# A change to a kernel

A Trainium2 kernel in raw Bass for eight cores. Each change is traced through the code before it is run; then its result is given, and at the end why.

## The inputs

From the reference program:

~~~python
kernel_name = 'mk_conv_attn_hybrid_d2_conv_nchw96_83e6d9'
~~~

The reference program's inputs, by name, type and shape, before any split over the cores:

~~~text
x: float32 [8, 96, 56, 56]
L0_conv_w_qkv: float32 [288, 96]
L0_conv_b_qkv: float32 [288]
L0_conv_w_dm: float32 [49, 64, 7, 7]
L0_conv_b_dm: float32 [49]
L0_conv_bias_table: float32 [49, 3]
L0_conv_w_proj: float32 [96, 96]
L0_conv_b_proj: float32 [96]
L1_attn_Wqkv: float32 [96, 288]
L1_attn_bqkv: float32 [288]
L1_attn_Wff: float32 [96, 96]
L1_attn_bff: float32 [96]
L1_ffn_W1: float32 [384, 96]
L1_ffn_b1: float32 [384]
L1_ffn_W2: float32 [96, 384]
L1_ffn_b2: float32 [96]
~~~

## The kernel

This version passes the check below. Parts that the changes do not touch are left out, as marked.

~~~python
import concourse.bass as bass
from concourse import mybir
from contextlib import ExitStack
F32, F32R, BF16 = mybir.dt.float32, mybir.dt.float32r, mybir.dt.bfloat16
F16, F8 = mybir.dt.float16, mybir.dt.float8e5
ALU = mybir.AluOpType
ACT = mybir.ActivationFunctionType
AX = mybir.AxisListType
CORES = 8
C, H, W = 96, 56, 56
N = H * W
NH, HD, WIN = 3, 32, 7
NO = WIN * WIN
PAD = WIN // 2
HP, WP = H + 2 * PAD, W + 2 * PAD
CA = C + 1
ROWS2 = H // 2
ROWP = HP // 2
NP = 7
TILES = 15
PN = ROWP * TILES
XN = HP * TILES
MN = ROWS2 * (W // 4)
YT = 4
ZERO, HALF, TWO, MTWO, ONE, MONE, INF = range(NP)
GROUPS = (2, 2, 2, 2, 2, 2, 1)
GSCALE = (-1.0 / 2, 32.0 / 45, 1.0 / 36, -1.0 / 60, -1.0 / 3, 1.0 / 9, 1.0)
XF_OPS = 12
XF_READY = (3, 2, 5, 6, 9, 10, 12)
XF_FREE = (2, 4, 6, 7)
COMB_READY = {HALF: 5, TWO: 10, MTWO: 12, ONE: 17, MONE: 19}
RAW = ((0, 8), (8, 16), (16, 24), (24, 31))
KH = 2 * HD
WSLOTS = 8
KDVE = (MTWO, MONE, INF)
KACT = (ZERO, HALF, TWO, ONE)
LAST_EV = 8
LAST_LG = 3
T = 4
TAPS_OF = {"P": (0, 4), "Q": (4, 3), "R": (7, 4)}
XT = 11
QK_ROWS = ((0, 9), (9, 8))
T = 4
QW = T + WIN - 1
NQ = QW * QW
NB1 = W // T
NB = NB1 * NB1
HB = NB // 2
UNITS = NH * 4
SEG, LEAD = 131, 30
NCH = 7
CP = N // NCH
CB = NB // NCH
SR = CP // W + 2 * PAD
VR = 6
QUADS = NB // 4
ZG = 4
ZSUB = [(0, 2), (2, 4), (4, 6), (6, 7)]
STRIPS = 5
PT = CP // 4
LH, LD = 6, 16
FF = 3
CHAIN = 4
NW = 16
AV = (("value_sum", 0, 0), ("windows", 0, 2), ("windows", 0, 3), ("project", 1), ("tok_split", 2),
      ("value_sum", 0, 1), ("tok_n", 2), ("residual", 1), ("windows", -1, 0), ("value_sum", 0, 2), ("tok_t", 1),
      ("value_sum", 0, 3), ("windows", -1, 1), ("gram", 2))
ONCE = {0: [("soft_max", UNITS - 2)], 1: [("soft_exp", UNITS - 2)], 2: [("probs", UNITS - 2)],
        3: [("soft_max", UNITS - 1)], 4: [("soft_exp", UNITS - 1), ("strip", 5)], 6: [("probs", UNITS - 1)],
        8: [("strip", 6)]}
SLOT = (("ln2_n", 1), ("attn", 0), ("hidden", 2, 0), ("ln2", 0), ("q_bf16", 1), ("hidden", 2, 1),
        ("hidden", 2, 2), ("ffn_out", 3), ("xq", 1), ("ffn_bias", 3))
def group_of_quad(q):
    return q // 7 * ZG + (q % 7) // 2
def order():
    out = [("single", ZERO), ("w", ZERO)] + [("raw", 0, n) for n in range(4)] + [("comb", HALF), ("xf", 0, 0), ("qk", 0, 0)]
    out += [("w", HALF), ("qk", 0, 1)]
    early = {(0, 0): [("comb", TWO), ("xf", 0, 1)], (0, 1): [("comb", MTWO)], (0, 2): [("comb", ONE)],
             (0, 3): [("comb", MONE)], (0, 5): [("xf", 1, 0)], (0, 6): [("xf", 1, 1)],
             (1, 5): [("xf", 2, 1)]}
    late = {(0, 1): [("xf", 0, 2)], (0, 2): [("xf", 0, 3), ("bias",), ("single", INF)], (0, 3): [("raw", 1, 0), ("raw", 1, 1)],
            (0, 4): [("raw", 1, 2), ("raw", 1, 3)], (0, 6): [("xf", 1, 2)], (1, 0): [("xf", 1, 3)],
            (1, 2): [("raw", 2, 0), ("raw", 2, 1)], (1, 3): [("raw", 2, 2), ("raw", 2, 3)], (1, 4): [("xf", 2, 0)],
            (1, 6): [("xf", 2, 2)], (2, 0): [("xf", 2, 3)], (2, 4): [("strip", 0), ("strip", 1)]}
    prep = 0
    for h in range(NH):
        for k in range(NP):
            out.append(("conv", h, k, 0))
            out += early.get((h, k), [])
            if h or k:
                out.append(("evac", h - (k == 0), (k - 1) % NP))
            if h and k < 4:
                out.append(("soft_max", 4 * h - 4 + k))
            if GROUPS[k] == 2:
                out.append(("conv", h, k, 1))
            ahead = NP * h + k + 2
            if h == 0 and k + 2 < NP:
                out.append(("w", k + 2))
            if ahead < NP * NH:
                out.append(("qk", *divmod(ahead, NP)))
            out += late.get((h, k), [])
            if h and k < 4:
                out.append(("soft_exp", 4 * h - 4 + k))
            if h and 1 <= k < 5:
                out.append(("probs", 4 * h - 5 + k))
            if h == 1 and k == 0:
                out.append(("quantise",))
            elif h and prep < 11:
                out.append(("prep", prep))
                prep += 1
            if h == NH - 1 and k == 6:
                out.append(("windows", 0))
    out += [("evac", NH - 1, INF)]
    out += [("strip", t) for t in range(2, 5)]
    g = UNITS - 4
    out += [("soft_max", g), ("soft_max", g + 1), ("windows", 1), ("soft_exp", g), ("probs", g), ("windows", 2), ("windows", 3),
            ("soft_exp", g + 1), ("probs", g + 1)]
    for k in range(NCH + 2):
        for what, behind, *m in AV:
            t = k - behind
            if 0 <= t < NCH:
                if what == "windows":
                    out += [("windows", t * 7 + q) for q in range(*ZSUB[m[0]]) if t * 7 + q >= 4]
                elif what == "value_sum":
                    out += [("value_sum", t * ZG + m[0])] + ONCE.get(t * ZG + m[0], [])
                else:
                    out.append((what, t, *m))
    out.append(("gram_sum",))
    out += [("chain", c) for c in range(CHAIN)]
    for k in range(NCH + 3):
        for what, behind, *m in SLOT:
            if what == "attn":
                out += [("attn", t) for t in (range(2) if k == 0 else (k + 1,)) if t < NCH]
            elif 0 <= k - behind < NCH:
                out.append((what, k - behind, *m))
    return out
ORDER = order()
def build(nc, x_d, w_qkv, b_qkv, w_dm, b_dm, table, w_proj, b_proj, wqkv1, bqkv1, wff, bff,
          w1, b1, w2, b2, out_d):
    ctx = ExitStack()
    with ctx:
        def sb(name, shape, dt=F32):
            return ctx.enter_context(nc.sbuf_tensor(name, shape, dt))
        x_img = x_d.rearrange("b c h w -> (b c) (h w)")
        out_img = out_d.rearrange("b c h w -> (b c) (h w)")
        PS = [ctx.enter_context(nc.psum_tensor(f"bank{b}", [128, 512], F32)) for b in range(8)]
        conv_ps = (PS[0], PS[1])
        raw_ps = (PS[2], PS[5])
        wt_ps = (PS[3], PS[4])
        pt_ps = PS[4]
        prep_ps = PS[7]
        win_ps, z_ps = (PS[2], PS[1], PS[0]), PS[6:8]
        proj_ps, tok1_ps, gram_ps = PS[5], PS[3], PS[4]
        tok_t_ps = PS[5]
        token_ps, attn_ps = (PS[3], PS[0]), (PS[6], PS[7])
        hid_ps, y_ps = (PS[5], PS[4], PS[1]), PS[2]
        ident = sb("ident", [128, 128])
        identb = sb("identb", [128, 128], BF16)
        x1 = sb("x1", [C, N])
        xp = sb("xp", [CA, HP * WP])
        ws = sb("ws", [128, 1576])
        lg = sb("lg", [2 * NO, T, MN])
        ev = sb("ev", [2 * NO, 7, MN])
        ex = sb("ex", [HB, 2, 8, NO])
        exw = sb("exw", [HB, 4, T * (SEG + 1)])
        ah = sb("ah", [128, NB, NH * T * T], F16)
        al = sb("al", [128, NB, NH * T * T], F16)
        gst = sb("gst", [C, NCH, 6]); gmv = sb("gmv", [C, 2]); gdv = sb("gdv", [C, 4])
        tst = sb("tst", [PT, 2, 4, 6]); tmv = sb("tmv", [PT, 2, 4, 2]); trs = sb("trs", [PT, 2, 4])
        mx = sb("mx", [HB, 2, 8]); sm = sb("sm", [HB, 2, 8]); rs = sb("rs", [HB, 8])
        mhalf = sb("mhalf", [128, 4])
        wqk = sb("wqk", [CA, NH, 2 * HD])
        wv = sb("wv", [C, CA])
        wpt = sb("wpt", [C, C])
        ph = sb("ph", [CA, NH, C])
        bo = sb("bo", [2 * NO, NH]); bdm = sb("bdm", [2 * NO, 1])
        bp = sb("bp", [C, 1])
        gmat = sb("gmat", [C, C])
        wa = sb("wa", [CA, 3 * C])
        wqt = sb("wqt", [C, CA])
        wf = sb("wf", [C, C])
        bfr = sb("bfr", [CA, C])
        mask = sb("mask", [C, C])
        m_m = sb("m_m", [CA, C])
        w1t = sb("w1t", [C, FF * 128], BF16)
        w2t = sb("w2t", [128, FF, C], BF16)
        b1q = sb("b1q", [128, FF]); b2q = sb("b2q", [C, 1])
        with ExitStack() as conv_ctx:
            dx = conv_ctx.enter_context(nc.sbuf_tensor("dx", [128, 6, PN], F32))
            gx = conv_ctx.enter_context(nc.sbuf_tensor("gx", [128, 4, PN], F32))
            rx = conv_ctx.enter_context(nc.sbuf_tensor("rx", [128, 2, PN], F32))
            pl = conv_ctx.enter_context(nc.sbuf_tensor("pl", [128, NP, PN], F32))
            qkh, qkl = (conv_ctx.enter_context(nc.sbuf_tensor(n, [128, NP, PN], F32R)) for n in ("qkh", "qkl"))
            wch, wcl = (conv_ctx.enter_context(nc.sbuf_tensor(n, [128, 2 * NP - 1, YT * 2 * NO], F32R))
                        for n in ("wch", "wcl"))
        vh = sb("vh", [NQ, VR, 4, 128], F16)
        vl = sb("vl", [NQ, VR, 4, 128], F16)
        strips = [sb(f"strip{t}", [CA, NB1 * SR * QW]) for t in range(STRIPS)]
        assert 2 * VR * 4 * 128 * 2 + 2 * NB1 * SR * QW * 4 <= (6 + 4 + 2 + NP) * PN * 4
        z_sb = sb("z_sb", [CA, 2, CB * NH * T * T])
        zx = sb("zx", [128, N])
        xo = sb("xo", [C, 2, CP])
        tok = sb("tok", [PT, 2, 4, CA])
        thl = sb("thl", [PT, 2, 4, 2, 128], F16)
        q8 = sb("q8", [PT, 4, C], F8)
        qb = sb("qb", [PT, 4, C], BF16)
        h16 = sb("h16", [128, 2, CP], F16)
# ... lines 208 to 232 left out
        names = """
         x_in0 x_in1 w_dm_in w_qk_in w_in const_ok dm_pad_ok wqk_pe wqk_ok wt_pe wch_ok wcl_ok one_ok comb_ok
         quant_ok quant_ok2 prep_pe prep_ok bias_ok
         gst_ok gn_st gn_mm gn_mean gn_var gn_var2 geps_ok gn_rs xn_ok xb_ok raw_mm raw_ok xf_ok
         qk_hi qk_lo conv_ok ev_act ev_free ev_ok lg_ok
# ... lines 238 to 243 left out
        S = {n: ctx.enter_context(nc.semaphore(n)) for n in names.split()}
        (x_in0, x_in1, w_dm_in, w_qk_in, w_in, const_ok, dm_pad_ok, wqk_pe, wqk_ok, wt_pe, wch_ok, wcl_ok, one_ok, comb_ok,
         quant_ok, quant_ok2, prep_pe, prep_ok, bias_ok,
         gst_ok, gn_st, gn_mm, gn_mean, gn_var, gn_var2, geps_ok, gn_rs, xn_ok, xb_ok, raw_mm, raw_ok, xf_ok,
         qk_hi, qk_lo, conv_ok, ev_act, ev_free, ev_ok, lg_ok,
# ... lines 249 to 256 left out
        N_CONST_GN, N_CONST_QK, N_CONST, N_WIN, N_ALL = 3, 9, 15, 17, 20
        xp_v = xp[:, :].rearrange("p (r c) -> p r c", c=WP)
        x1_rows = x1[:, :].rearrange("p (r c) -> p r c", c=W)
        XN_ROWS = ((0, 32), (32, H))
        def product(h, k):
            return NP * h + k
        def raw_bank(n):
            return raw_ps[n % 2]
        def conv_bank(gg):
            return conv_ps[gg % 2][0:2 * NO, 0:MN]
        def weight(k, grp):
            return 2 * k + grp
        def tap(x):
            return s_raw.rearrange("p (c y x) -> p y c x", y=WIN, x=WIN)[:, :, :, x]
        def mix(n):
            return s_mix[0:NO, n, :, :]
        def combined(k, grp):
            return s_w[0:NO, weight(k, grp) % WSLOTS, KH:KH * (WIN + 1)].rearrange("p (y c) -> p y c", c=KH)
        def wt_bank(k, grp):
            return wt_ps[weight(k, grp) % 2][:, 0:YT * 2 * NO]
        def diagonal(slot, vy):
            flat = exw[:, slot * 2 + vy, 0:T * (SEG + 1)]
            return flat.rearrange("p (x s) -> p x s", s=SEG + 1)[:, :, LEAD:LEAD + WIN * QW]\
                .rearrange("p x (i j) -> p x i j", j=QW)[:, :, :, 0:WIN]
        def unit(g):
            return g // 2 % 2, g // 4, g % 2
        def lt_bank(g):
            return PS[6] if g % 2 and g < UNITS - 2 else PS[3]
        def lg_v(g, x):
            half, h, a = unit(g)
            return lg[:, x, (2 * a + half) * HB:(2 * a + half + 1) * HB]
        def probs_v(t, g, vy):
            half, h, a = unit(g)
            n0 = h * T * T + (2 * a + vy) * T
            return t[0:NQ, half * HB:(half + 1) * HB, n0:n0 + T]
        def probs_bank(g, vy):
            return lt_bank(g) if vy else pt_ps
        def probs_ps(g, vy):
            return probs_bank(g, vy)[0:NQ, 0:T * HB].rearrange("p (b x) -> p b x", x=T)
        def win_v(q):
            return win_ps[q % 3][0:NQ, 0:4 * CA].rearrange("p (b c) -> p b c", c=CA)
        def strip_wait(e, t):
            e.wait_ge(strip_ok, t + 1)
        def run(stages):
            for what, *a in ORDER:
                if what in stages:
                    stages[what](*a)
        block = ctx.enter_context(nc.Block())
        @block.sync
        def _(e):
# ... lines 307 to 309 left out
            for dst, src in (
                    (s_qkv, w_qkv.rearrange("(m o) c -> o m c", m=3)),
                    (wqk[C:CA, :, 0:HD], b_qkv[0:C].rearrange("(a h o) -> a h o", a=1, h=NH)),
                    (wqk[C:CA, :, HD:2 * HD], b_qkv[C:2 * C].rearrange("(a h o) -> a h o", a=1, h=NH))):
                e.dma_start(dst, src, allow_slow_non_contiguous=True).then_inc(w_qk_in, 16)
            e.dma_start(s_raw, w_dm.rearrange("o c y x -> o (c y x)")).then_inc(w_dm_in, 16)
            for dst, src in (
# ... lines 317 to 325 left out
                    (wf[:, :], wff), (bfr[C:CA, :], bff.rearrange("(a o) -> a o", a=1))):
                e.dma_start(dst, src, allow_slow_non_contiguous=True).then_inc(w_in, 16)
            def ffn_out(t):
                e.wait_ge(o_ok, t + 1)
                e.dma_start(out_img[:, t * CP:(t + 1) * CP], xo[:, t % 2, :]).then_inc(out_ok[t % 2], 16)
            run({"ffn_out": ffn_out})
            for k in range(2):
                e.wait_ge(out_ok[k], 16 * ((NCH + 1 - k) // 2))
        @block.gpsimd
        def _(e):
            made = [0]
            def const(ins):
                ins.then_inc(const_ok, 1)
                made[0] += 1
                e.wait_ge(const_ok, made[0])
            def blocks(m, side):
                mv = m[:, :].rearrange("p (g r) -> p g r", r=side)
                const(e.affine_select(out=mv, in_=mv, compare_op=ALU.is_ge, fill=0.0, base=0,
                                      pattern=[[-side, C // side], [0, side]], channel_multiplier=1))
                const(e.affine_select(out=mv, in_=mv, compare_op=ALU.is_ge, fill=0.0, base=side - 1,
                                      pattern=[[side, C // side], [0, side]], channel_multiplier=-1))
            const(e.memset(gmat[:, :], 1.0 / 3))
            blocks(gmat, 3)
            assert made[0] == N_CONST_GN
            const(e.memset(ident[:, :], 0.0))
            const(e.affine_select(out=ident[:, :], in_=ident[:, :], compare_op=ALU.not_equal, fill=1.0, base=0,
                                  pattern=[[-1, 128]], channel_multiplier=1))
            const(e.memset(mhalf[:, :], -0.5))
            e.memset(xp[:, 0:PAD * WP + PAD], 0.0)
            e.memset(xp[:, (HP - PAD) * WP - PAD:HP * WP], 0.0)
            const(e.memset(bass.AP(xp, PAD * WP + PAD + W, [[HP * WP, CA], [WP, H - 1], [1, 2 * PAD]]), 0.0))
            const(e.memset(xp_v[C:CA, PAD:PAD + H, PAD:PAD + W], 1.0))
            const(e.memset(bass.AP(pl, INF * PN + TILES - 1, [[NP * PN, 128], [TILES, ROWP]]), 0.0))
            assert made[0] == N_CONST_QK
            e.wait_ge(gn_var2, 1)
            e.tensor_scalar(gdv[:, 3:4], gdv[:, 3:4], 1e-5, None, ALU.add).then_inc(geps_ok, 1)
            e.wait_ge(geps_ok, 1)
            e.tensor_tensor(gdv[:, 3:4], gdv[:, 3:4], mhalf[0:C, 0:1], ALU.pow).then_inc(gn_rs, 1)
            const(e.memset(exw[:, :, :], 0.0))
            const(e.tensor_copy(identb[:, :], ident[:, :]))
            const(e.memset(mask[:, :], float(LD) ** -0.5))
            blocks(mask, LD)
            const(e.memset(bfr[0:C, :], 0.0))
            assert made[0] == N_CONST
            def strip_part(t):
                if t == 0:
                    e.wait_ge(qk_lo, NP * NH)
                    const(e.memset(vh[:, :, :, CA:128], 0.0))
                    const(e.memset(vl[:, :, :, CA:128], 0.0))
                    assert made[0] == N_WIN
                elif 1 < t < STRIPS:
                    e.wait_ge(conv_ok, NP * NH)
                elif t >= STRIPS:
                    e.wait_ge(win_ok, 7 * (t - STRIPS + 1))
                src = bass.AP(xp, 2 * T * t * WP, [[HP * WP, CA], [T, NB1], [WP, SR], [1, QW]])
                dst = strip_buf[t % STRIPS].rearrange("p (b y x) -> p b y x", y=SR, x=QW)
                e.tensor_copy(dst, src).then_inc(strip_ok, 1)
                if t == 2:
                    const(e.memset(tok[:, :, :, C:CA], 1.0))
                    const(e.memset(thl[:, 0, :, :, CA:128], 0.0))
                    const(e.memset(thl[:, 1, :, :, CA:128], 0.0))
                    assert made[0] == N_ALL
            def rstd(n):
                e.wait_ge(mv_ok, n + 1)
                e.tensor_scalar(trs[:, n % 2, :], tmv[:, n % 2, :, 1], 1e-5, None, ALU.add).then_inc(eps_ok, 1)
                e.wait_ge(eps_ok, n + 1)
                e.tensor_tensor(trs[:, n % 2, :], trs[:, n % 2, :], mhalf[0:PT, :], ALU.pow).then_inc(trs_ok, 1)
            def tok_split(t):
                e.wait_ge(th_ok, t + 1)
                e.tensor_tensor(thl[:, t % 2, :, 1, 0:CA], tok[:, t % 2, :, :],
                                thl[:, t % 2, :, 0, 0:CA], ALU.subtract).then_inc(tl_ok, 1)
            def ffn_out(t):
                e.wait_ge(y16b_ok, t + 1)
                if t >= 2:
                    e.wait_ge(out_ok[t % 2], 16 * (t // 2))
                e.tensor_tensor(xo[:, t % 2, :], x1[:, t * CP:(t + 1) * CP], y16, ALU.add).then_inc(o_ok, 1)
            run({"strip": strip_part, "tok_t": rstd, "tok_split": tok_split,
                 "ln2": lambda t: rstd(NCH + t), "ffn_out": ffn_out})
        @block.tensor
        def _(e):
            e.wait_ge(const_ok, N_CONST_GN)
            e.wait_ge(gn_st, 1)
            e.matmul(raw_ps[1][0:C, 0:1], gmat[:, :], gmv[:, 0:1], start=True, stop=True).then_inc(gn_mm, 1)
            e.wait_ge(gn_var, 1)
            e.matmul(raw_ps[1][0:C, 0:1], gmat[:, :], gdv[:, 2:3], start=True, stop=True).then_inc(gn_mm, 1)
            e.wait_ge(const_ok, N_CONST_QK)
            e.wait_ge(w_qk_in, 16 * 3)
            for m in range(2):
                e.transpose(PS[6 + m][0:C, 0:C], s_qkv[:, m, :], ident[0:C, 0:C]).then_inc(wqk_pe, 1)
            def weights(k):
                if k in (ZERO, INF):
                    e.wait_ge(one_ok, 1 if k == ZERO else 2)
                    e.wait_ge(dm_pad_ok, 1)
                else:
                    e.wait_ge(comb_ok, COMB_READY[k])
                for grp in range(GROUPS[k]):
                    n = weight(k, grp)
                    if n >= 2:
                        e.wait_ge(wcl_ok, n - 1)
                    for yy in range(2 * YT):
                        last = e.transpose(wt_bank(k, grp)[:, yy * NO:(yy + 1) * NO],
                                           s_w[0:NO, n % WSLOTS, yy * KH:yy * KH + 2 * KH], ident[0:NO, 0:NO])
                    last.then_inc(wt_pe, 1)
            def raw(h, n):
                g = 4 * h + n
                if h == 0:
                    e.wait_ge(wqk_ok, 3)
                    e.wait_ge(gn_var2, 1)
                    e.wait_ge(xn_ok, 1 if n < 2 else 2)
                if g >= 2:
                    e.wait_ge(raw_ok, g - 1)
                r0, r1 = RAW[n]
                for f in range(2):
                    last = e.matmul(raw_bank(g)[64 * f:64 * f + 64, 0:(r1 - r0) * WP], wqk[:, h, :],
                                    xp_v[:, 2 * r0 + f:2 * r1:2, :], start=True, stop=True)
                last.then_inc(raw_mm, 1)
            def conv(h, k, part):
                gg = product(h, k)
                if part == 0:
                    if h == 0:
                        e.wait_ge(wcl_ok, weight(k, GROUPS[k] - 1) + 1)
                    e.wait_ge(qk_lo, gg + 1)
                    if k >= 2:
                        if k - 2 in KACT:
                            e.wait_ge(ev_act, len(KACT) * h + KACT.index(k - 2) + 1)
                        else:
                            e.wait_ge(ev_free, len(KDVE) * h + KDVE.index(k - 2) + 1)
                    elif h:
                        e.wait_ge(ev_free, len(KDVE) * (h - 1) + KDVE.index(k + NP - 2) + 1)
                for y in range(YT):
                    for term, (wt, src) in enumerate(((wch, qkh), (wch, qkl), (wcl, qkh))):
                        rhs = bass.AP(src, k * PN + y * TILES + part, [[NP * PN, 128], [TILES, 2], [2 * TILES, NB1], [1, NB1]])
                        last = e.matmul(conv_bank(gg), wt[:, weight(k, part), y * 2 * NO:(y + 1) * 2 * NO], rhs,
                                        start=(part == 0 and y == 0 and term == 0),
                                        stop=(part == GROUPS[k] - 1 and y == YT - 1 and term == 2))
                if part == GROUPS[k] - 1:
                    last.then_inc(conv_ok, 1)
            def prep(n):
                b = prep_ps
                if n == 0:
                    e.wait_ge(w_in, 16 * NW)
                    e.wait_ge(const_ok, N_CONST)
                else:
                    e.wait_ge(prep_ok, n)
                if n == 0:
                    ins = e.transpose(b[0:C, 0:C], s_proj, ident[0:C, 0:C])
                elif n == 1:
                    ins = e.transpose(b[0:C, 0:CA], wa[:, 0:C], ident[0:CA, 0:CA])
                elif n < 2 + FF:
                    e.wait_ge(quant_ok2, 1)
                    ins = e.transpose(b[0:C, 0:64].bitcast(BF16), s_w1b[:, n - 2, :], identb[:, :])
                elif n < 2 + 2 * FF:
                    m = n - 2 - FF
                    ins = e.transpose(b[:, 0:C // 2].bitcast(BF16), s_w2b[:, m * 128:(m + 1) * 128],
                                      identb[0:C, 0:C])
                else:
                    h = n - 2 - 2 * FF
                    ins = e.matmul(b[0:CA, 0:C], wv[h * HD:(h + 1) * HD, :], wpt[h * HD:(h + 1) * HD, :],
                                   start=True, stop=True)
                ins.then_inc(prep_pe, 1)
            def soft_max(g):
                e.wait_ge(lg_ok, LAST_LG * (g // 4 + 1))
                e.wait_ge(ev_free, len(KDVE) * (g // 4 + 1))
                if g == UNITS - 1:
                    e.wait_ge(al_ok, 2 * g)
                elif g >= 2:
                    e.wait_ge(al_ok, 2 * g - 2)
                for x in range(T):
                    last = e.transpose(lt_bank(g)[0:HB, x * 2 * NO:(x + 1) * 2 * NO], lg_v(g, x),
                                       ident[0:2 * NO, 0:2 * NO])
                last.then_inc(lt_ok, 1)
            def probs(g):
                e.wait_ge(exw_ok, g + 1)
                if g:
                    e.wait_ge(al_ok, 2 * g - 1)
                for vy in range(2):
                    o0 = LEAD - QW * (2 * (g % 2) + vy)
                    for px in range(T):
                        o = px * SEG + o0
                        last = e.transpose(probs_bank(g, vy)[0:NQ, px:T * (HB - 1) + px + 1:T],
                                           exw[:, g % 2 * 2 + vy, o:o + NQ], ident[0:HB, 0:HB])
                    last.then_inc(pt_ok, 1)
            def windows(q):
                t = q // 7
                if q % 7 == 0:
                    strip_wait(e, t)
                if q == 0:
                    e.wait_ge(raw_ok, 4 * NH)
                elif q == 1:
                    e.wait_ge(ev_free, len(KDVE) * NH - 1)
                elif q == 2:
                    e.wait_ge(ev_free, len(KDVE) * NH)
                else:
                    e.wait_ge(vl_ok, q - 2)
                for b in range(4):
                    by, bx = (4 * q + b) // NB1 - 2 * t, (4 * q + b) % NB1
                    o = (bx * SR + T * by) * QW
                    last = e.transpose(win_ps[q % 3][0:NQ, b * CA:(b + 1) * CA],
                                       strip_buf[t % STRIPS][:, o:o + NQ], ident[0:CA, 0:CA])
                last.then_inc(win_ok, 1)
            def value_sum(zg):
                t, sub = divmod(zg, ZG)
                q0, q1 = 7 * t + ZSUB[sub][0], 7 * t + ZSUB[sub][1]
                e.wait_ge(vl_ok, q1)
                e.wait_ge(al_ok, 2 * UNITS if 4 * q1 > HB else 2 * UNITS - 4)
                if zg >= 2:
                    e.wait_ge(z_ok, zg - 1)
                else:
                    e.wait_ge(prep_ok, 11)
                for q in range(q0, q1):
                    for b in range(4):
                        blk = 4 * q + b
                        o = (blk - 4 * q0) * NH * T * T
                        for n, (a, v) in enumerate(((ah, vh), (al, vh), (ah, vl))):
                            last = e.matmul(z_ps[zg % 2][:, o:o + NH * T * T], v[:, q % VR, b, :],
                                            a[0:NQ, blk, :], start=(n == 0), stop=(n == 2))
                last.then_inc(z_mm, 1)
            def project(t):
                e.wait_ge(z_ok, ZG * (t + 1))
                e.wait_ge(raw_ok, 4 * NH)
                e.wait_ge(xt_t, max(t - 1, 0))
                zv = z_sb[:, t % 2, :].rearrange("p (b n) -> p b n", b=CB)
                for h in range(NH):
                    last = e.matmul(proj_ps[0:C, 0:CP], ph[:, h, :], zv[:, :, h * T * T:(h + 1) * T * T],
                                    start=(h == 0), stop=(h == NH - 1))
                last.then_inc(proj_ok, 1)
            def to_tokens(bank, t):
                for k in range(4):
                    last = e.transpose(bank[0:PT, k * C:(k + 1) * C],
                                       x1[:, t * CP + k * PT:t * CP + (k + 1) * PT], ident[0:C, 0:C])
                return last
            def tok_transpose(t):
                e.wait_ge(x1_ok, t + 1)
                e.wait_ge(tok_ok, t)
                e.wait_ge(al_ok, 2 * UNITS)
                to_tokens(tok1_ps, t).then_inc(tok_t, 1)
            def gram(t):
                e.wait_ge(x1_ok, min(t + 2, NCH))
                e.wait_ge(xt_t, t)
                e.wait_ge(tok_ok, t + 1)
                for k in range(4):
                    e.transpose(tok_t_ps[0:CA, k * PT:(k + 1) * PT], tok[:, t % 2, k, :], ident[0:PT, 0:PT])
                e.wait_ge(tl_ok, t + 1)
                for k in range(4):
                    for n, (a, b) in enumerate(((0, 0), (0, 1), (1, 0))):
                        last = e.matmul(gram_ps[:, 0:CA], thl[:, t % 2, k, a, :], thl[:, t % 2, k, b, 0:CA],
                                        start=(t == 0 and k == 0 and n == 0),
                                        stop=(t == NCH - 1 and k == 3 and n == 2))
                last.then_inc(gram_ok, 1)
            def chain(c):
                if c == 0:
                    e.wait_ge(gs_ok, 1)
                    e.wait_ge(xt_t, NCH)
                else:
                    e.wait_ge(chain_ok, c)
                lhs, rhs, m = ((gs, wa[:, 2 * C:3 * C], CA), (t_m, wa[:, C:2 * C], C),
                               (kv, wf[:, :], C), (wqt[:, :], r_m, CA))[c]
                e.matmul(hid_ps[0][0:m, 0:C], lhs, rhs, start=True, stop=True).then_inc(chain_mm, 1)
            def attn(t):
                e.wait_ge(chain_ok, CHAIN)
                e.wait_ge(t1_ok, max(t - 1, 0))
                e.matmul(attn_ps[t % 2][0:C, 0:CP], m_m[:, :], zx[0:CA, t * CP:(t + 1) * CP],
                         start=True, stop=True).then_inc(attn_mm, 1)
            def ln2(t):
                e.wait_ge(t1_ok, t + 1)
                e.wait_ge(xq_ok, max(t - 1, 0))
                to_tokens(token_ps[t % 2], t).then_inc(t1_t, 1)
            def xq_part(t):
                e.wait_ge(qb_ok, t + 1)
                for k in range(4):
                    last = e.transpose(token_ps[t % 2][0:C, k * PT // 2:(k + 1) * PT // 2].bitcast(BF16),
                                       qb[:, k, :], identb[0:PT, 0:PT])
                last.then_inc(xq_t, 1)
            def hidden(t, part):
                if part == 0:
                    e.wait_ge(xq_ok, t + 1)
                    for m in range(FF):
                        if t:
                            e.wait_ge(h16_ok, FF * (t - 1) + m + 1)
                        e.matmul(hid_ps[m][:, 0:CP], w1t[:, m * 128:(m + 1) * 128], xq[t % 2], start=True, stop=True)\
                         .then_inc(hid_mm, 1)
            def ffn_out(t):
                e.wait_ge(h8_ok, FF * (t + 1))
                e.wait_ge(y16_ok, t)
                for m in range(FF):
                    last = e.matmul(y_ps[0:C, 0:CP], w2t[:, m, :], h8[:, t % 2, m, :],
                                    start=(m == 0), stop=(m == FF - 1))
                last.then_inc(y_mm, 1)
            run({"w": weights, "raw": raw, "conv": conv, "prep": prep, "soft_max": soft_max, "probs": probs, "windows": windows,
                 "value_sum": value_sum, "project": project, "tok_t": tok_transpose, "gram": gram, "chain": chain,
                 "attn": attn, "ln2": ln2, "xq": xq_part, "hidden": hidden, "ffn_out": ffn_out})
        @block.scalar
        def _(e):
            def copy(out, in_):
                return e.activation(out, in_, ACT.Copy)
            def scaled(out, in_, by):
                return e.activation(out, in_, ACT.Copy, scale=by)
            def single(k):
                if k == ZERO:
                    e.wait_ge(w_dm_in, 16)
                    copy(combined(ZERO, 0), tap(0))
                    copy(combined(ZERO, 1), tap(4)).then_inc(one_ok, 1)
                else:
                    e.wait_ge(wt_pe, weight(INF, 0) - WSLOTS + 1)
                    copy(combined(INF, 0), tap(3)).then_inc(one_ok, 1)
            def weights_high(k):
                for grp in range(GROUPS[k]):
                    e.wait_ge(wt_pe, weight(k, grp) + 1)
                    scaled(wch[:, weight(k, grp), :], wt_bank(k, grp), GSCALE[k]).then_inc(wch_ok, 1)
            def raw(h, n):
                g = 4 * h + n
                e.wait_ge(raw_mm, g + 1)
                if h and n == 0:
                    e.wait_ge(xf_ok, XF_OPS * h)
                r0, r1 = RAW[n]
                src = bass.AP(raw_bank(g), 0, [[512, 128], [1, 6], [WP, r1 - r0], [T, TILES]])
                copy(dx[:, :, r0 * TILES:r1 * TILES].rearrange("p s (r n) -> p s r n", n=TILES), src)\
                    .then_inc(raw_ok, 1)
            def qk(h, k):
                gg = product(h, k)
                e.wait_ge(xf_ok, XF_OPS * h + XF_READY[k])
                if h:
                    e.wait_ge(conv_ok, gg - NP + 1)
                copy(qkh[:, k, :], pl[:, k, :]).then_inc(qk_hi, 1)
            def evac(h, k):
                if k in KACT:
                    e.wait_ge(conv_ok, product(h, k) + 1)
                    e.wait_ge(ev_ok, LAST_EV * h)
                    if k == ONE:
                        e.wait_ge(ev_free, len(KDVE) * h + 1)
                    slot = {ZERO: 0, HALF: 1, TWO: 2, ONE: 2}[k]
                    copy(ev[:, slot, :], conv_bank(product(h, k))).then_inc(ev_act, 1)
            def quantise():
                e.wait_ge(w_in, 16 * NW)
                e.wait_ge(xn_ok, len(XN_ROWS))
                e.activation(x1[:, :], x1[:, :], ACT.Identity, bias=bp[:, 0:1]).then_inc(xb_ok, 1)
            def soft_max(g):
                e.wait_ge(sub_ok, g + 1)
                e.activation(ex[:, g % 2, :, :], ex[:, g % 2, :, :], ACT.Exp).then_inc(ex_ok, 1)
            def probs(g):
                if g == 0:
                    e.wait_ge(wcl_ok, 2 * NP - 1)
                for vy in range(2):
                    e.wait_ge(pt_ok, 2 * g + vy + 1)
                    copy(probs_v(ah, g, vy), probs_ps(g, vy)).then_inc(ah_ok, 1)
            def windows(q):
                e.wait_ge(win_ok, q + 1)
                if q == 0:
                    e.wait_ge(const_ok, N_WIN)
                if q >= VR:
                    e.wait_ge(z_mm, group_of_quad(q - VR) + 1)
                copy(vh[:, q % VR, :, 0:CA], win_v(q)).then_inc(vh_ok, 1)
            def value_sum(zg):
                t, sub = divmod(zg, ZG)
                e.wait_ge(z_mm, zg + 1)
                if sub == 0 and t >= 2:
                    e.wait_ge(proj_ok, t - 1)
                n0, n1 = (4 * NH * T * T * b for b in ZSUB[sub])
                copy(z_sb[:, t % 2, n0:n1], z_ps[zg % 2][0:CA, 0:n1 - n0]).then_inc(z_ok, 1)
            def tok_split(t):
                e.wait_ge(tok_ok, t + 1)
                if t >= 2:
                    e.wait_ge(gram_ok, t - 1)
                else:
                    e.wait_ge(const_ok, N_ALL)
                copy(thl[:, t % 2, :, 0, 0:CA], tok[:, t % 2, :, :]).then_inc(th_ok, 1)
            def gram(t):
                e.wait_ge(gram_ok, t + 1)
                copy(zx[0:CA, t * CP:(t + 1) * CP], tok_t_ps[0:CA, 0:CP]).then_inc(xt_t, 1)
            def q_bf16(t):
                e.wait_ge(q8_ok, t + 1)
                e.wait_ge(xq_t, t)
                copy(qb[:, :, :], q8[:, :, :]).then_inc(qb_ok, 1)
            def xq_part(t):
                e.wait_ge(xq_t, t + 1)
                if t >= 2:
                    e.wait_ge(hid_mm, FF * (t - 1))
                copy(xq[t % 2], token_ps[t % 2][0:C, 0:CP // 2].bitcast(BF16)).then_inc(xq_ok, 1)
            def hidden(t, m):
                f = FF * t + m
                e.wait_ge(hid_mm, f + 1)
                e.wait_ge(h8_ok, max(f - 1, 0))
                h = h16[:, f % 2, :]
                copy(h, hid_ps[m][:, 0:CP]).then_inc(h16_ok, 1)
                if m < FF - 1:
                    e.wait_ge(h16_ok, f + 1)
                    e.activation(h, h, ACT.Relu, bias=b1q[:, m:m + 1]).then_inc(h16b_ok, 1)
            def ffn_out(t):
                e.wait_ge(y_mm, t + 1)
                e.wait_ge(o_ok, t)
                copy(y16, y_ps[0:C, 0:CP]).then_inc(y16_ok, 1)
            run({"single": single, "w": weights_high, "raw": raw, "qk": qk, "evac": evac, "quantise": quantise, "soft_max": soft_max, "probs": probs,
                 "windows": windows, "value_sum": value_sum, "tok_split": tok_split, "gram": gram, "q_bf16": q_bf16,
                 "xq": xq_part, "hidden": hidden, "ffn_out": ffn_out})
        @block.vector
        def _(e):
# ... lines 722 to 741 left out
            e.wait_ge(wqk_pe, 1)
            e.tensor_scalar(wqk[0:C, :, 0:HD], PS[6][0:C, 0:C].rearrange("p (h o) -> p h o", h=NH), scale,
                            None, ALU.mult).then_inc(wqk_ok, 1)
            e.wait_ge(wqk_pe, 2)
            e.tensor_copy(wqk[0:C, :, HD:2 * HD], PS[7][0:C, 0:C].rearrange("p (h o) -> p h o", h=NH))\
             .then_inc(wqk_ok, 1)
            e.wait_ge(gn_rs, 1)
# ... lines 749 to 752 left out
            def mixed(out, a, by, b):
                if mixes[0]:
                    e.wait_ge(comb_ok, mixes[0])
                mixes[0] += 1
                e.scalar_tensor_tensor(out, a, by, b, ALU.mult, ALU.add).then_inc(comb_ok, 1)
            def combine(k):
                if weight(k, 1) >= WSLOTS:
                    e.wait_ge(wt_pe, weight(k, 1) - WSLOTS + 1)
                if k == HALF:
                    e.wait_ge(w_dm_in, 16)
                    a, b = combined(k, 0), combined(k, 1)
# ... lines 764 to 777 left out
                elif k == ONE:
# ... lines 779 to 782 left out
                    mixed(combined(k, 1), tap(5), 1.0, mix(2))
                else:
                    mixed(combined(k, 0), mix(1), -1.0, mix(0))
                    mixed(combined(k, 1), tap(5), -1.0, mix(2))
                assert mixes[0] == COMB_READY[k]
            def weights_low(k):
                for grp in range(GROUPS[k]):
                    n = weight(k, grp)
                    e.wait_ge(wch_ok, n + 1)
                    e.scalar_tensor_tensor(wcl[:, n, :], wt_bank(k, grp), GSCALE[k], wch[:, n, :].bitcast(F32),
                                           ALU.mult, ALU.subtract).then_inc(wcl_ok, 1)
            steps = [0]
            def stepped(out, a, by, b):
                if steps[0]:
                    e.wait_ge(xf_ok, steps[0])
                steps[0] += 1
                e.scalar_tensor_tensor(out, a, by, b, ALU.mult, ALU.add).then_inc(xf_ok, 1)
            def flat(t, a, b):
                return t[:, a:b, :].rearrange("p s n -> p (s n)")
            def transform(h, step):
                if h:
                    e.wait_ge(qk_lo, NP * (h - 1) + XF_FREE[step])
                if step == 0:
                    e.wait_ge(raw_ok, 4 * h + 4)
                    stepped(flat(gx, 0, 4), flat(dx, 0, 4), -1.0, flat(dx, 2, 6))
                    stepped(flat(pl, ZERO, HALF + 1), flat(gx, 0, 2), -4.0, flat(gx, 2, 4))
                    stepped(pl[:, ZERO, :], pl[:, ZERO, :], -0.5, pl[:, HALF, :])
                elif step == 1:
                    stepped(flat(rx, 0, 2), flat(gx, 1, 3), -0.5, flat(gx, 2, 4))
                    stepped(pl[:, TWO, :], rx[:, 0, :], 2.0, rx[:, 1, :])
                    stepped(pl[:, MTWO, :], rx[:, 0, :], -2.0, rx[:, 1, :])
                elif step == 2:
# ... lines 815 to 817 left out
                    stepped(pl[:, MONE, :], rx[:, 0, :], -1.0, rx[:, 1, :])
                else:
                    g0, g2 = (gx[:, n, :].rearrange("p (r n) -> p r n", n=TILES) for n in (0, 2))
                    w1, w2 = (pl[:, n, :].rearrange("p (r n) -> p r n", n=TILES)[:, :, 0:TILES - 1]
                              for n in (HALF, INF))
                    stepped(w2, g2[:, :, 0:TILES - 1], -4.0, g0[:, :, 1:TILES])
                    stepped(w2, w1, -0.5, w2)
            def bias():
                e.wait_ge(w_in, 16 * NW)
                e.tensor_scalar(bo[:, :], bo[:, :], bdm[:, 0:1], None, ALU.add).then_inc(bias_ok, 1)
            def quantise():
                e.wait_ge(w_in, 16 * NW)
                e.tensor_copy(s_w1q, s_w1, saturate=False)
                e.tensor_copy(s_w2q, s_w2, saturate=False)
                e.tensor_copy(s_b1q, s_b1, saturate=False)
                e.tensor_copy(s_b2q, s_b2, saturate=False).then_inc(quant_ok, 1)
                e.wait_ge(quant_ok, 1)
                e.tensor_copy(s_w1b, s_w1q)
                e.tensor_copy(b1q[:, :], s_b1q)
                e.tensor_copy(b2q[:, :], s_b2q)
                e.tensor_copy(s_w2b, s_w2q).then_inc(quant_ok2, 1)
            def prep(n):
                e.wait_ge(prep_pe, n + 1)
                b = prep_ps
# ... lines 842 to 847 left out
                elif n < 2 + 2 * FF:
                    ins = e.tensor_copy(w2t[:, n - 2 - FF, :], b[:, 0:C // 2].bitcast(BF16))
                else:
                    ins = e.tensor_copy(ph[:, n - 2 - 2 * FF, :], b[0:CA, 0:C])
                ins.then_inc(prep_ok, 1)
            def qk(h, k):
                e.wait_ge(qk_hi, product(h, k) + 1)
                e.tensor_tensor(qkl[:, k, :], pl[:, k, :], qkh[:, k, :].bitcast(F32), ALU.subtract).then_inc(qk_lo, 1)
            def evac(h, k):
# ... lines 857 to 877 left out
                elif k == MONE:
# ... lines 879 to 889 left out
                    e.scalar_tensor_tensor(d, d, 0.125, e1, ALU.mult, ALU.add).then_inc(ev_ok, 1)
                else:
                    e.wait_ge(ev_ok, n0 + 8)
                    e.tensor_tensor(lg[:, 3, :], d, m, ALU.add).then_inc(ev_free, 1)
            def soft_max(g):
                e.wait_ge(lt_ok, g + 1)
                lt = lt_bank(g)[0:HB, 0:8 * NO].rearrange("p (x o) -> p x o", o=NO)
                e.tensor_reduce(mx[:, g % 2, :], lt, axis=AX.X, op=ALU.max).then_inc(mx_ok, 1)
                e.wait_ge(mx_ok, g + 1)
                e.wait_ge(exw_ok, max(g - 1, 0))
                e.tensor_tensor(ex[:, g % 2, :, :], lt, mx[:, g % 2, :].unsqueeze(2).to_broadcast([HB, 8, NO]),
                                ALU.subtract).then_inc(sub_ok, 1)
            def soft_exp(g):
                e.wait_ge(ex_ok, g + 1)
                e.tensor_reduce(sm[:, g % 2, :], ex[:, g % 2, :, :], axis=AX.X, op=ALU.add).then_inc(sm_ok, 1)
# ... lines 905 to 915 left out
                last.then_inc(exw_ok, 1)
            def probs(g):
                for vy in range(2):
                    e.wait_ge(ah_ok, 2 * g + vy + 1)
                    e.tensor_tensor(probs_v(al, g, vy), probs_ps(g, vy), probs_v(ah, g, vy), ALU.subtract)\
                     .then_inc(al_ok, 1)
            def windows(q):
                e.wait_ge(vh_ok, q + 1)
                e.tensor_tensor(vl[:, q % VR, :, 0:CA], win_v(q), vh[:, q % VR, :, 0:CA], ALU.subtract)\
                 .then_inc(vl_ok, 1)
            def residual(t):
                e.wait_ge(proj_ok, t + 1)
                e.wait_ge(xb_ok, 1)
                for br in range(2):
                    o = t * CP + br * T * W
                    rows = x1[:, o:o + T * W].rearrange("p (y b x) -> p b y x", b=NB1, x=T)
                    pv = proj_ps[0:C, br * T * W:(br + 1) * T * W].rearrange("p (b y x) -> p b y x", b=NB1, x=T)
                    last = e.tensor_tensor(rows, pv, rows, ALU.add)
                last.then_inc(x1_ok, 1)
            def token_stats(n, bank):
                for k in range(4):
                    last = e.bn_stats(tst[:, n % 2, k, :], bank[0:PT, k * C:(k + 1) * C])
                last.then_inc(st_ok, 1)
                e.wait_ge(st_ok, n + 1)
                for k in range(4):
                    last = e.bn_aggr(tmv[:, n % 2, k, :], tst[:, n % 2, k, :])
                last.then_inc(mv_ok, 1)
            def normalise(n, bank, out, done, **kw):
                e.wait_ge(trs_ok, n + 1)
                for k in range(4):
                    last = e.tensor_scalar(out[:, k, 0:C], bank[0:PT, k * C:(k + 1) * C], tmv[:, n % 2, k, 0:1],
                                           trs[:, n % 2, k:k + 1], ALU.subtract, ALU.mult, **kw)
                last.then_inc(done, 1)
            def tok_transpose(t):
                e.wait_ge(tok_t, t + 1)
                token_stats(t, tok1_ps)
            def tok_n(t):
                if t >= 2:
                    e.wait_ge(gram_ok, t - 1)
                    e.wait_ge(tl_ok, t - 1)
                normalise(t, tok1_ps, tok[:, t % 2, :, :], tok_ok)
            def gram_sum():
                e.wait_ge(gram_ok, NCH)
                e.tensor_copy(gs, gram_ps[0:CA, 0:CA]).then_inc(gs_ok, 1)
            def chain(c):
                e.wait_ge(chain_mm, c + 1)
                b = hid_ps[0]
                if c == 0:
                    ins = e.tensor_copy(t_m, b[0:CA, 0:C])
                elif c == 1:
                    ins = e.tensor_tensor(kv, b[0:C, 0:C], mask[:, :], ALU.mult)
                elif c == 2:
                    ins = e.tensor_copy(r_m, b[0:C, 0:C])
                else:
                    ins = e.tensor_tensor(m_m[:, :], b[0:CA, 0:C], bfr[:, :], ALU.add)
                ins.then_inc(chain_ok, 1)
            def attn(t):
                e.wait_ge(attn_mm, t + 1)
                v = x1[:, t * CP:(t + 1) * CP]
                e.tensor_tensor(v, attn_ps[t % 2][0:C, 0:CP], v, ALU.add).then_inc(t1_ok, 1)
            def ln2(t):
                e.wait_ge(t1_t, t + 1)
                token_stats(NCH + t, token_ps[t % 2])
            def ln2_n(t):
                e.wait_ge(qb_ok, t)
                normalise(NCH + t, token_ps[t % 2], q8[:, :, :], q8_ok, saturate=False)
            def hidden(t, m):
# ... lines 983 to 988 left out
                if m < FF - 1:
                    e.wait_ge(h16b_ok, (FF - 1) * t + m + 1)
                else:
                    e.tensor_scalar(h, h, b1q[:, m:m + 1], 0.0, ALU.add, ALU.max).then_inc(h16c_ok, 1)
                    e.wait_ge(h16c_ok, t + 1)
                e.tensor_copy(h8[:, t % 2, m, :], h, saturate=False).then_inc(h8_ok, 1)
            def ffn_bias(t):
                e.wait_ge(y16_ok, t + 1)
                e.tensor_scalar(y16, y16, b2q[:, 0:1], None, ALU.add).then_inc(y16b_ok, 1)
            run({"comb": combine, "w": weights_low, "xf": transform, "bias": bias, "quantise": quantise, "prep": prep, "qk": qk,
                 "evac": evac, "soft_max": soft_max, "soft_exp": soft_exp, "probs": probs, "windows": windows,
                 "residual": residual, "tok_t": tok_transpose, "tok_n": tok_n, "gram_sum": gram_sum, "chain": chain,
                 "attn": attn, "ln2": ln2, "ln2_n": ln2_n, "hidden": hidden, "ffn_bias": ffn_bias})
_INS = ["x", "L0_conv_w_qkv", "L0_conv_b_qkv", "L0_conv_w_dm", "L0_conv_b_dm", "L0_conv_bias_table",
        "L0_conv_w_proj", "L0_conv_b_proj", "L1_attn_Wqkv", "L1_attn_bqkv", "L1_attn_Wff", "L1_attn_bff",
        "L1_ffn_W1", "L1_ffn_b1", "L1_ffn_W2", "L1_ffn_b2"]
def kernel(**inputs):
# ... lines 1006 to 1010 left out
    for name in _INS:
        a = np.ascontiguousarray(inputs[name])
        for core in range(CORES):
            maps[core][f"in_{name}"] = a[core:core + 1] if name == "x" else a
        shape = maps[0][f"in_{name}"].shape
        args.append(nc.dram_tensor(f"in_{name}", shape, mybir.dt.from_np(a.dtype), kind="ExternalInput").ap())
    args.append(nc.dram_tensor("out_0", (1, C, H, W), F32, kind="ExternalOutput").ap())
# ... lines 1018 to 1021 left out
~~~

## The check

Each version is built for the chip and then run in the instruction-level simulator with its race detector on. The run must end, and the outputs must be finite and agree with the reference within bounds. A version can fail by a data race, a semaphore race, a deadlock, NaN or inf, wrong values, a read of memory that it has not written, or a refusal by the build. The simulator fills memory that was never written with NaN and refuses most reads of bytes that still belong to an earlier tile. The race detector takes semaphore waits and drains, with what follows from them, as order. Queue order serves between TensorE's matmuls and transposes, except in the row-tile case below; on another engine it does not order a compute instruction's write after an earlier compute instruction's read, whatever the distance. It also counts as data races, when nothing orders them, two engines on one PSUM bank and 32-partition quadrant, reads included; two matmuls from different row tiles of one tiling mode into one bank and quadrant; and two Pool instructions in which different Q7 cores both read or both write the same 16 partitions, the cores being counted from each operand's start partition. A wait on an engine's compute instruction covers its earlier compute instructions. Most reads of SBUF or PSUM bytes last written under another tensor's name are refused, padding included.

## Change 1, to the kernel above

~~~diff
--- before.py
+++ after.py
@@ -73,7 +73,7 @@
 def group_of_quad(q):
     return q // 7 * ZG + (q % 7) // 2
 def order():
-    out = [("single", ZERO), ("w", ZERO)] + [("raw", 0, n) for n in range(4)] + [("comb", HALF), ("xf", 0, 0), ("qk", 0, 0)]
+    out = [("spin", 0, 8), ("single", ZERO), ("w", ZERO)] + [("raw", 0, n) for n in range(4)] + [("comb", HALF), ("xf", 0, 0), ("qk", 0, 0)]
     out += [("w", HALF), ("qk", 0, 1)]
     early = {(0, 0): [("comb", TWO), ("xf", 0, 1)], (0, 1): [("comb", MTWO)], (0, 2): [("comb", ONE)],
              (0, 3): [("comb", MONE)], (0, 5): [("xf", 1, 0)], (0, 6): [("xf", 1, 1)],
@@ -113,8 +113,8 @@
     out += [("evac", NH - 1, INF)]
     out += [("strip", t) for t in range(2, 5)]
     g = UNITS - 4
-    out += [("soft_max", g), ("soft_max", g + 1), ("windows", 1), ("soft_exp", g), ("probs", g), ("windows", 2), ("windows", 3),
-            ("soft_exp", g + 1), ("probs", g + 1)]
+    out += [("spin", 1, 12), ("soft_max", g), ("soft_max", g + 1), ("windows", 1), ("spin", 1, 12), ("soft_exp", g), ("probs", g), ("windows", 2), ("windows", 3),
+            ("spin", 1, 8), ("soft_exp", g + 1), ("probs", g + 1)]
     for k in range(NCH + 2):
         for what, behind, *m in AV:
             t = k - behind
@@ -426,6 +426,9 @@
                         last = e.transpose(wt_bank(k, grp)[:, yy * NO:(yy + 1) * NO],
                                            s_w[0:NO, n % WSLOTS, yy * KH:yy * KH + 2 * KH], ident[0:NO, 0:NO])
                     last.then_inc(wt_pe, 1)
+            def spin(late, count):
+                for n in range(count):
+                    e.matmul((PS[7] if late else PS[1])[:, 0:128], ident[:, :], ident[:, :], start=True, stop=True)
             def raw(h, n):
                 g = 4 * h + n
                 if h == 0:
@@ -611,7 +614,7 @@
                     last = e.matmul(y_ps[0:C, 0:CP], w2t[:, m, :], h8[:, t % 2, m, :],
                                     start=(m == 0), stop=(m == FF - 1))
                 last.then_inc(y_mm, 1)
-            run({"w": weights, "raw": raw, "conv": conv, "prep": prep, "soft_max": soft_max, "probs": probs, "windows": windows,
+            run({"spin": spin, "w": weights, "raw": raw, "conv": conv, "prep": prep, "soft_max": soft_max, "probs": probs, "windows": windows,
                  "value_sum": value_sum, "project": project, "tok_t": tok_transpose, "gram": gram, "chain": chain,
                  "attn": attn, "ln2": ln2, "xq": xq_part, "hidden": hidden, "ffn_out": ffn_out})
         @block.scalar
~~~

### Trace

1. The diff, in order.
   - `order()` start: adds `("spin", 0, 8)` before `("single", ZERO)`.
   - `order()` tail: adds `("spin", 1, 12)` before `soft_max(8)`, `("spin", 1, 12)` after `windows(1)`, and `("spin", 1, 8)` after `windows(3)`.
   - PE block: new `spin`, fp32 matmuls of `ident` by `ident` into `PS[1]` or `PS[7]`, columns 0:128, 128 partitions. It waits on nothing and increments nothing.
   - PE `run` table: adds `"spin"`. The other engines have no such key, so they skip it.

2. Operands of the matmul. `ident` is `[128, 128]` F32 in SBUF, and the output takes 512 bytes of one 2 KiB bank. `gmat` is already multiplied in fp32 in the same form. The operands are legal.

3. Is `ident` written before the first spin? Pool constants count as follows: `gmat` 1, two from `blocks` make 3, the `ident` memset is 4 and its `affine_select` 5. PE has passed `e.wait_ge(const_ok, N_CONST_QK)`, which is 9, before `run`. Each `const` also waits on its own count, so 9 covers 5. No later line shown writes `ident`.

4. The early spin on `PS[1]`. The first other user is `conv(0, HALF)`, gg = 1, with `start=(part == 0 and y == 0 and term == 0)`, on the same engine. The Trainium skill's PSUM page says `first_mm` clears the bits of the bank in the written quadrants, so left-over identity values are overwritten. ACT reads that bank only after `conv_ok` 2. All these matmuls contract over 128 rows, so there is no second row tile. Closed.

5. Users of `PS[7]`: the second `wqk` transpose, `prep_ps`, `z_ps[1]`, `attn_ps[1]`. `z_ps[1]` is first used by `value_sum(1)`, which for `zg < 2` runs `e.wait_ge(prep_ok, 11)`. That wait shows the bank must be free of the DVE evacuations of `prep`. `spin` has no such wait.

6. When does the last `prep` run? It is skipped at h = 1, k = 0, so preps 0 to 5 fall at h = 1, k = 1..6, and 6 to 10 at h = 2, k = 0..4. `prep(10)` is therefore the last entry of iteration (2, 4). PE writes `b[0:CA, 0:C]` and increments `prep_pe` to 11. DVE then waits for 11 and reads it in `e.tensor_copy(ph[:, n - 2 - 2 * FF, :], b[0:CA, 0:C])`, raising `prep_ok` to 11.

7. Does PE meet, between `prep(10)` and the first late spin, a wait that implies `prep_ok` 11? PE's entries there are `conv(2, 5, 0)`, `conv(2, 5, 1)`, `conv(2, 6, 0)` and `windows(0)`.
   - `conv(2, 5)`: `qk_lo` 20, and for k - 2 = MTWO, `ev_free` 3*2 + 0 + 1 = 7. That comes from `evac(2, 3)`, placed in iteration (2, 4) ahead of `prep(10)` on DVE.
   - `conv(2, 6)`: `qk_lo` 21. `qk(2, 6)` has `ahead` = 20 and is also in iteration (2, 4), before `prep(10)`. For k - 2 = ONE it waits for `ev_act` 4*2 + 3 + 1 = 12.
   - `ev_act` 12 is ACT's copy of `evac(2, 4)`. Its waits are `conv_ok` 19, `ev_ok` 16 and `ev_free` 7. ACT's preceding work, `qk(2, 6)` and `probs(7)`, depends on DVE work that also precedes `prep(10)`.
   - `windows(0)`: `strip_ok` 1 and `raw_ok` 12. Pool's strip 0 waits for `qk_lo` 21; `raw_ok` is ACT's older work.

   No chain reaches DVE's copy of `prep(10)`. `evac` is partly left out, but the DVE portions these waits name stand before `prep(10)` in DVE order.

8. Consequence. The first spin matmul writes `PS[7]` partitions 0 to 127, columns 0 to 127, with nothing ordering it after the DVE read of the same columns. Both touch the same bank and quadrants. It is an unordered write after read and a bank conflict, whatever the elapsed time between them. The PSUM page's warning is to guard by bank and quadrant with a semaphore.

9. Remaining late spins. `soft_max(8)` waits for `ev_free` 9, from `evac(2, INF)`, which DVE runs after `prep(10)`. The second and third spins come after it, so they are ordered. `value_sum(1)` follows on PE and starts each group with `start=(n == 0)`. `soft_max(9)` uses bank 6, so no clash with 7.

10. Other effects: no semaphore is altered, so no new deadlock or semaphore race arises. Unwritten memory is not read. Only the first late spin is at fault, and it lacks order on every schedule. Forecast: a data race on `PS[7]` between the first `("spin", 1, 12)` and DVE's evacuation of `prep(10)`.

Verdict before the run: it fails with a data race (chance of passing: 6 in 100).

### Result

The version failed with a data race.

~~~text
PsumBankConflict: PSUM bank conflict (core 0): PE WRITE(bank7) and the earlier DVE READ(bank7) both use PSUM bank 7, partitions 0-31, and nothing orders them: the earlier instruction is DVE instruction #226 and engine PE is only synchronized with DVE instructions through #223.
Prior Instruction I-3630 : DVE TensorCopy wait:S[prep_pe]>=11 out=[dt.float32@ph_set+192:[[288, 97], [1, 96]]] in=[dt.float32@bank7_set:[[512, 97], [1, 96]]]  update:S[prep_ok]++1
Current Instruction I-1111 :  PE Matmult out=[dt.float32@bank7_set:[[512, 128], [1, 128]]] in=[dt.float32@ident_set:[[128, 128], [1, 128]], dt.float32@ident_set:[[128, 128], [1, 128]]] start_tensor_calc=True stop_tensor_calc=True tile_size=(128, 128) tile_position=(0, 0) 
~~~

## Trying a fix

Steps 6 to 8 found this fault: the Matmult I-1111 is the first late spin, and TensorCopy I-3630, DVE #226, is `prep(10)` reading bank 7, while PE is ordered only through #223. A repair must make PE wait for `prep_ok` 11 before the late spins.

~~~diff
--- before.py
+++ after.py
@@ -428,4 +428,6 @@
                     last.then_inc(wt_pe, 1)
             def spin(late, count):
+                if late:
+                    e.wait_ge(prep_ok, 11)
                 for n in range(count):
                     e.matmul((PS[7] if late else PS[1])[:, 0:128], ident[:, :], ident[:, :], start=True, stop=True)
~~~

The eleventh increment of `prep_ok` comes from the reported copy, so every late spin follows the last DVE read of bank 7. PE has issued all eleven preps by then, and DVE's work up to `prep(10)` needs nothing from PE behind this wait, so a deadlock is unlikely. The count never exceeds 11. `value_sum(1)` still restarts its groups. A second fault on bank 1, through left-out lines, is a small remaining risk. Chance of passing: 95 in 100.

The patched version passed the check.

The run confirms that waiting for `prep_ok` 11 clears the race without a deadlock; the patched version was not run on a chip. The patch cures the fault and keeps every spin; the first late spin can no longer overlap that copy. "must make PE wait for `prep_ok` 11" is too strong: a spin placed after `soft_max(8)` has `ev_free` 9. "the last DVE read of bank 7" is false: `attn` reads `attn_ps[1]` later.

## Why change 1 failed

The deciding rule is that accesses by two engines to one PSUM bank and quadrant need an order between them. It is the check's rule, and the Trainium skill's PSUM page gives the same guard by bank and quadrant.

Before the change, the next writer of `PS[7]` after the preps was `value_sum(1)`, and its `e.wait_ge(prep_ok, 11)` ordered it after the copy, as the `ev_free` 9 that `soft_max(8)` waits for had already done. On a chip an overlap would raise `PSUM_COLLISION` and could put wrong data in `ph`; how often the two would overlap was not measured.

The trace in hindsight. Steps 6 and 7 decided it: the first placed `prep(10)`, and the second showed that none of the waits PE meets before the spin covers its copy. Both hold.

Step 7 leaned on `evac`, partly left out, for `ev_free` 7; the message's "only synchronized with DVE instructions through #223" settles that. Step 9's ordering of the later spins through `ev_free` 9 also rests on `evac`, whose last line for INF is printed. The patched version repeats its wait in those spins, so its run does not test that ordering alone. It does settle the early spin on `PS[1]` for the checker.

To carry over. When filler matmuls are added on a PSUM bank that was free only later in the order, find the last earlier read or write of that bank and quadrant by each other engine and check that the waits TensorE has already met, or one that is added, imply its completion; the bank's next original user may carry the needed wait, as `value_sum(1)` does here.
